# A change to a kernel

A Trainium2 kernel in Tile. Each change is traced through the code before it is run; then its result is given, and at the end why.

## The inputs

From the reference program:

~~~python
kernel_name = 'mk_recurrent_d1_jaxref_r8_1856e0'
~~~

The reference program's inputs, by name, type and shape:

~~~text
L0_attn_x: float32 [2, 1024, 512]
L0_attn_w_qkv: float32 [1536, 512]
L0_attn_b_qkv: float32 [1536]
L0_attn_w_out: float32 [512, 512]
L0_attn_b_out: float32 [512]
L0_ffn_w_gate: float32 [8, 170, 64]
L0_ffn_w_up: float32 [8, 170, 64]
L0_ffn_w_down: float32 [8, 64, 170]
~~~

## The kernel

This version passes the check below. Lines that stand in the diff are not repeated here, as marked.

~~~python
from contextlib import ExitStack
import numpy as np
import concourse.bass as bass
import concourse.tile as tile
from concourse import mybir
from concourse.masks import make_identity
from concourse._compat import with_exitstack
F32 = mybir.dt.float32
F32R = mybir.dt.float32r
BF16 = mybir.dt.bfloat16
AF = mybir.ActivationFunctionType
# ... lines 12 to 17 stand in the diff
H, HD = 32, 16
NG = H // 4
KD = D // P
C8, H8 = D // 8, 170
HID = 8 * H8
NM = (HID + P - 1) // P
# ... lines 24 to 29 stand in the diff
    for i in range(1, 8):
        s[0, i, i] = 1.0
        s[i, 0, i] = 1.0
        s[i, i, 0] = -1.0
    for a, b, c in _TRIPLES:
        for x, y, z in ((a, b, c), (b, c, a), (c, a, b)):
            s[x, y, z] = 1.0
            s[y, x, z] = -1.0
    terms = {}
    for (j, i, k), sign in s.items():
        assert (i, k) not in terms
        terms[i, k] = (j, sign)
    assert len(terms) == 64
    return terms
TERMS = octonion_terms()
@with_exitstack
def kernel_body(
    ctx: ExitStack,
    tc: tile.TileContext,
    x: bass.AP,
    wqk: bass.AP,
    wv: bass.AP,
    wo: bass.AP,
    bqk: bass.AP,
    bv: bass.AP,
    bo: bass.AP,
    wg: bass.AP,
    wu: bass.AP,
    wd: bass.AP,
    cmask: bass.AP,
    calibi: bass.AP,
    conehot: bass.AP,
    csel: bass.AP,
    out: bass.AP,
):
    nc = tc.nc
    const = ctx.enter_context(tc.tile_pool(name="const", bufs=1))
    ident = const.tile([P, P], F32, name="ident")
    make_identity(nc, ident)
    ones = const.tile([64, P], F32, name="ones")
    nc.gpsimd.memset(ones, 1.0)
# ... lines 71 to 77 stand in the diff
        mu = wpool.tile([P, KD, HID], F32R, name="mu")
        md = wpool.tile([P, NM, D], F32R, name="md")
        scale = {n: wpool.tile([P, 3], F32, name=f"sc_{n}") for n in "gud"}
        copies = [0]
        def signed_copy(dst, src, sign):
            n = copies[0] % 4
            copies[0] += 1
            if n == 1:
                nc.scalar.mul(dst, src, sign)
            elif n == 3:
                nc.gpsimd.tensor_scalar_mul(dst, src, sign)
            else:
                nc.vector.tensor_scalar_mul(dst, src, sign)
        with tc.tile_pool(name="prep", bufs=2) as prep, tc.tile_pool(
            name="xin", bufs=6
        ) as xin, tc.tile_pool(name="nat", bufs=1) as natp, tc.tile_pool(
            name="ps_tr", bufs=3, space=PSUM
        ) as ps_tr, tc.tile_pool(name="ps_sum", bufs=2, space=PSUM) as ps_sum:
            def load_weight(src, name):
                w = prep.tile([P, HID], F32, tag="w", name=f"w_{name}", bufs=3)
                nc.scalar.dma_start(out=w[0:64, :], in_=src)
                nc.scalar.dma_start(out=w[64:128, :], in_=src)
                return w
            def ternary(w, name):
                part = prep.tile([64, 1], F32, tag="part", name=f"part_{name}")
                nc.vector.tensor_reduce(
                    part, w[0:64, :], AX.X, ALU.add, apply_absolute_value=True
                )
                tot = ps_sum.tile([P, 1], F32, tag="tot", name=f"tot_{name}")
                nc.tensor.matmul(tot, lhsT=ones, rhs=part, start=True, stop=True)
                sc = scale[name]
                n = 1.0 / (64 * HID)
                nc.vector.tensor_scalar_mul(sc[:, 0:1], tot, n)
                nc.vector.tensor_scalar_mul(sc[:, 1:2], sc[:, 0:1], 0.5)
                nc.vector.tensor_scalar_mul(sc[:, 2:3], sc[:, 0:1], -0.5)
                q = prep.tile([P, HID], F32, tag="q", name=f"q_{name}")
                nc.vector.tensor_scalar(q, w, sc[:, 2:3], None, ALU.is_lt)
                nc.vector.scalar_tensor_tensor(w, w, sc[:, 1:2], q, ALU.is_gt, ALU.subtract)
            def expand_in(w, m):
                for kt in range(KD):
                    for k in range(8):
                        for r in range(2):
                            j, sign = TERMS[2 * kt + r, k]
                            signed_copy(
                                m[r * 64 : (r + 1) * 64, kt, k * H8 : (k + 1) * H8],
                                w[r * 64 : (r + 1) * 64, j * H8 : (j + 1) * H8],
                                sign,
                            )
            def expand_down(w):
                nat = natp.tile([P, 4, HID], F32, name="nat")
                for kp in range(4):
                    for r in range(2):
                        for i in range(8):
                            j, sign = TERMS[i, 2 * kp + r]
                            signed_copy(
                                nat[r * 64 : (r + 1) * 64, kp, i * H8 : (i + 1) * H8],
                                w[r * 64 : (r + 1) * 64, j * H8 : (j + 1) * H8],
                                sign,
                            )
                for mt in range(NM):
                    fs = min(P, HID - mt * P)
                    pt = ps_tr.tile([P, 512], F32, tag="tr", name=f"ptd_{mt}")
                    for kp in range(4):
                        nc.tensor.transpose(
                            pt[:fs, kp * P : (kp + 1) * P],
                            nat[:, kp, mt * P : mt * P + fs],
                            ident,
                        )
                    nc.scalar.copy(md[:fs, mt, :], pt[:fs, :])
            def layer_norm(t):
                xt = xin.tile([P, D], F32, tag="xt", name=f"xt_{t}")
                nc.sync.dma_start(out=xt, in_=x[t * P : (t + 1) * P, :])
                st = prep.tile([P, 6], F32, tag="st", name=f"st_{t}")
                nc.vector.bn_stats(st, xt)
                mv = prep.tile([P, 2], F32, tag="mv", name=f"mv_{t}")
                nc.vector.bn_aggr(mv, st)
                sd = prep.tile([P, 1], F32, tag="sd", name=f"sd_{t}")
                nc.scalar.activation(sd, mv[:, 1:2], AF.Sqrt, bias=eps)
                rs = prep.tile([P, 1], F32, tag="rs", name=f"rs_{t}")
                nc.vector.reciprocal(rs, sd)
                xn = xin.tile([P, D], F32, tag="xn", name=f"xn_{t}", bufs=3)
                nc.vector.tensor_scalar(xn, xt, mv[:, 0:1], rs, ALU.subtract, ALU.mult)
                pt = ps_tr.tile([P, KD, P], F32, tag="tr", name=f"ptx_{t}")
# ... lines 161 to 166 stand in the diff
            for t in range(4):
                layer_norm(t)
            ternary(wgt, "g")
            ternary(wut, "u")
            expand_in(wgt, mg)
            expand_in(wut, mu)
            for t in range(4, NT // P):
                layer_norm(t)
            ternary(wdt, "d")
            expand_down(wdt)
        with tc.tile_pool(name="xs", bufs=2) as xs, tc.tile_pool(
            name="hid", bufs=3
        ) as hid, tc.tile_pool(name="ps_g", bufs=2, space=PSUM) as ps_g, tc.tile_pool(
            name="ps_u", bufs=2, space=PSUM
        ) as ps_u, tc.tile_pool(name="ps_d", bufs=1, space=PSUM) as ps_d:
            NB = NT // 512
            halves, downs = {}, {}
            def split(tb):
                src = xnT[:, :, tb * 512 : (tb + 1) * 512]
                xh = xs.tile([P, KD, 512], F32R, tag="xh", name=f"xh_{tb}")
                xl = xs.tile([P, KD, 512], F32R, tag="xl", name=f"xl_{tb}")
                nc.gpsimd.tensor_copy(xh, src)
                nc.vector.tensor_tensor(xl, src, xh, ALU.subtract)
                halves[tb] = (xh, xl)
            def gate_up(tb, mt):
                fs = min(P, HID - mt * P)
                rows = slice(mt * P, mt * P + fs)
                pg = ps_g.tile([P, 512], F32, tag="pg", name=f"pg_{tb}_{mt}")
                pu = ps_u.tile([P, 512], F32, tag="pu", name=f"pu_{tb}_{mt}")
                for ps, m in ((pg, mg), (pu, mu)):
                    for kt in range(KD):
                        for n, part in enumerate(halves[tb]):
                            nc.tensor.matmul(
                                ps[:fs, :],
                                lhsT=m[:, kt, rows],
                                rhs=part[:, kt, :],
                                start=(kt == 0 and n == 0),
                                stop=(kt == KD - 1 and n == 1),
                            )
                sg = hid.tile([P, 512], F32, tag="sg", name=f"sg_{tb}_{mt}")
                nc.scalar.activation(sg[:fs, :], pg[:fs, :], AF.Silu, scale=scale["g"][:fs, 0:1])
                h = hid.tile([P, 512], F32, tag="h", name=f"h_{tb}_{mt}")
                nc.vector.scalar_tensor_tensor(
                    h[:fs, :], pu[:fs, :], scale["u"][:fs, 0:1], sg[:fs, :], ALU.mult, ALU.mult
                )
                hh = hid.tile([P, 512], F32R, tag="hh", name=f"hh_{tb}_{mt}")
                hl = hid.tile([P, 512], F32R, tag="hl", name=f"hl_{tb}_{mt}")
                nc.scalar.copy(hh[:fs, :], h[:fs, :])
                nc.gpsimd.tensor_tensor(hl[:fs, :], h[:fs, :], hh[:fs, :], ALU.subtract)
                downs[tb, mt] = (hh, hl)
            def down(tb, mt):
                fs = min(P, HID - mt * P)
                if mt == 0:
                    downs[tb] = [
                        ps_d.tile([P, 512], F32, tag=f"pd{st}", name=f"pd_{tb}_{st}")
                        for st in range(4)
                    ]
                parts = downs.pop((tb, mt))
                for st, pd in enumerate(downs[tb]):
                    for n, part in enumerate(parts):
                        nc.tensor.matmul(
                            pd,
                            lhsT=part[:fs, st * P : (st + 1) * P],
                            rhs=md[:fs, mt, :],
                            start=(mt == 0 and n == 0),
                            stop=(mt == NM - 1 and n == 1),
# ... lines 233 to 241 stand in the diff
                if mt == 4 and tb + 1 < NB:
                    split(tb + 1)
                gate_up(tb, mt)
                if n:
# ... lines 246 to 310 stand in the diff
                    ps[:, 0:256],
                    lhsT=xnT[:, c, b * S + kt * P : b * S + (kt + 1) * P],
                    rhs=wv_sb[:, c, hh * 256 : (hh + 1) * 256],
                    start=(c == 0),
# ... lines 315 to 522 stand in the diff
    pos = np.arange(1 - S, 1, dtype=np.float32)
    alibi = np.float32(4.0) * (slopes[:, None] * pos[None, :])
    onehot = np.zeros((H, NG, P), np.float32)
    for h in range(H):
        onehot[h, h // 4, 32 * (h % 4) + ROW_A] = 1.0
    mask = np.where(
        np.arange(512)[None, :] - 384 > np.arange(P)[:, None], np.float32(-BIG), np.float32(0.0)
    ).astype(np.float32)
    sel = np.zeros((P, 2, 4, HD), np.float32)
    for i in range(4):
        sel[32 * i + HD, 0, i, :] = 1.0
        for d in range(HD):
            sel[32 * i + d, 1, i, d] = 1.0
    return {
        "cmask": mask,
        "calibi": alibi.astype(np.float32),
        "conehot": onehot.reshape(H, NG * P),
        "csel": sel.reshape(P, 128),
    }
def _layout(i):
    a = {k: np.asarray(v) for k, v in i.items()}
    w, bias = a["L0_attn_w_qkv"], a["L0_attn_b_qkv"]
    wqk = np.zeros((NG, P, KD, 2, 4, 32), w.dtype)
    wqk[..., :HD] = w[: 2 * D].reshape(2, NG, 4, HD, KD, P).transpose(1, 5, 4, 0, 2, 3)
    bqk = np.zeros((4, 32, 2, NG), bias.dtype)
    bqk[:, :HD] = bias[: 2 * D].reshape(2, NG, 4, HD).transpose(2, 3, 0, 1)
    bqk[:, ROW_A, 0, :] = 1.0
    bqk[:, ROW_M, 1, :] = -1.0
    return {
        "x": a["L0_attn_x"].reshape(NT, D),
        "wqk": wqk.reshape(NG, P, KD * 2 * P),
        "wv": w[2 * D :].T,
        "wo": a["L0_attn_w_out"].T,
        "bqk": bqk.reshape(P, 2 * NG),
        "bv": bias[2 * D :],
        "bo": a["L0_attn_b_out"],
        "wg": a["L0_ffn_w_gate"].transpose(2, 0, 1).reshape(C8, HID),
        "wu": a["L0_ffn_w_up"].transpose(2, 0, 1).reshape(C8, HID),
        "wd": a["L0_ffn_w_down"].transpose(1, 0, 2).reshape(C8, HID),
        **_constants(),
    }
def kernel(**inputs):
    import concourse.bacc as bacc
    from concourse.bass_utils import run_bass_kernel_spmd as run
    nc = bacc.Bacc("TRN2", target_bir_lowering=False, num_devices=1)
    arrays, args = {}, []
    for name, v in _layout(inputs).items():
        v = np.ascontiguousarray(v)
        arrays[f"in_{name}_dram"] = v
        args.append(
            nc.dram_tensor(
                f"in_{name}_dram", v.shape, mybir.dt.from_np(v.dtype), kind="ExternalInput"
            ).ap()
        )
    args.append(nc.dram_tensor("out_0_dram", (NT, D), F32, kind="ExternalOutput").ap())
    with tile.TileContext(nc) as tc:
        kernel_body(tc, *args)
    r = run(nc, [arrays], core_ids=[0])
    return r.results[0]["out_0_dram"].reshape(B, S, D)
~~~

## The check

Each version is built for the chip and then run in the instruction-level simulator with its race detector on. The run must end, and the outputs must be finite and agree with the reference within bounds. A version can fail by a data race, a semaphore race, a deadlock, NaN or inf, wrong values, a read of memory that it has not written, or a refusal by the build. The simulator fills memory that was never written with NaN and refuses most reads of bytes that still belong to an earlier tile. Tile gives a tile its slot at its first write; tiles of one tag take their slots in the order in which the code first writes them, while other ready work may be reordered; a deadlock over slots is found when the kernel is built.

## Change 1, to the kernel above

~~~diff
--- before.py
+++ after.py
@@ -12,6 +12,7 @@
 ALU = mybir.AluOpType
 AX = mybir.AxisListType
 PSUM = bass.MemoryType.PSUM
+DRAM = bass.MemoryType.DRAM
 P = 128
 B, S, D = 2, 1024, 512
 NT = B * S
@@ -24,6 +25,7 @@
 EPS = 1e-5
 BIG = 1e30
 ROW_M, ROW_A = 16, 17
+NR = 68
 _TRIPLES = [(1, 2, 3), (1, 4, 5), (1, 7, 6), (2, 4, 6), (2, 5, 7), (3, 4, 7), (3, 6, 5)]
 def octonion_terms():
     s = {(0, 0, 0): 1.0}
@@ -71,7 +73,8 @@
     eps = const.tile([P, 1], F32, name="eps")
     nc.gpsimd.memset(eps, EPS)
     xnT = const.tile([P, KD, NT], F32, name="xnT")
-    gate = const.tile([P, NT // P, D], F32, name="gate")
+    dram = ctx.enter_context(tc.tile_pool(name="dram", bufs=1, space=DRAM))
+    gate = dram.tile([NT // P, P, D], F32, name="gate")
     with ExitStack() as ff:
         wpool = ff.enter_context(tc.tile_pool(name="ffw", bufs=1))
         mg = wpool.tile([P, KD, HID], F32R, name="mg")
@@ -161,6 +164,14 @@
                 for c in range(KD):
                     nc.tensor.transpose(pt[:, c, :], xn[:, c * P : (c + 1) * P], ident)
                 nc.scalar.copy(xnT[:, :, t * P : (t + 1) * P], pt)
+            al_dram = dram.tile([2, H, S], F32, name="al_dram")
+            al = natp.tile([H, S], F32, tag="al", name="al")
+            nc.scalar.dma_start(out=al, in_=calibi)
+            al2 = natp.tile([H, 2, S], F32R, tag="al2", name="al2")
+            nc.vector.tensor_copy(al2[:, 0, :], al)
+            nc.vector.tensor_tensor(al2[:, 1, :], al, al2[:, 0, :].bitcast(F32), ALU.subtract)
+            for n in range(2):
+                nc.sync.dma_start(out=al_dram[n], in_=al2[:, n, :].bitcast(F32))
             wgt = load_weight(wg, "g")
             wut = load_weight(wu, "u")
             wdt = load_weight(wd, "d")
@@ -233,9 +244,9 @@
                         )
                 if mt == NM - 1:
                     for st, pd in enumerate(downs[tb]):
-                        nc.scalar.activation(
-                            gate[:, tb * 4 + st, :], pd, AF.Silu, scale=scale["d"][:, 0:1]
-                        )
+                        ga = hid.tile([P, 512], F32, tag="ga", name=f"ga_{tb}_{st}", bufs=2)
+                        nc.scalar.activation(ga, pd, AF.Silu, scale=scale["d"][:, 0:1])
+                        nc.sync.dma_start(out=gate[tb * 4 + st], in_=ga)
             split(0)
             work = [(tb, mt) for tb in range(NB) for mt in range(NM)]
             for n, (tb, mt) in enumerate(work):
@@ -246,65 +257,73 @@
                     down(*work[n - 1])
             down(*work[-1])
     aw = ctx.enter_context(tc.tile_pool(name="aw", bufs=1))
-    wqp = ctx.enter_context(tc.tile_pool(name="wqp", bufs=2))
-    qkp = ctx.enter_context(tc.tile_pool(name="qkp", bufs=2))
+    wqp = ctx.enter_context(tc.tile_pool(name="wqp", bufs=1))
+    stg = ctx.enter_context(tc.tile_pool(name="stg", bufs=2))
     vp = ctx.enter_context(tc.tile_pool(name="vp", bufs=2))
-    pp = ctx.enter_context(tc.tile_pool(name="pp", bufs=7))
+    pp = ctx.enter_context(tc.tile_pool(name="pp", bufs=2))
     op = ctx.enter_context(tc.tile_pool(name="op", bufs=1))
     wk = ctx.enter_context(tc.tile_pool(name="wk", bufs=2))
-    ps_s = ctx.enter_context(tc.tile_pool(name="ps_s", bufs=4, space=PSUM))
-    ps_o = ctx.enter_context(tc.tile_pool(name="ps_o", bufs=2, space=PSUM))
+    spill = ctx.enter_context(tc.tile_pool(name="spill", bufs=2, space=DRAM))
+    ps_e = ctx.enter_context(tc.tile_pool(name="ps_e", bufs=3, space=PSUM))
+    ps_x = ctx.enter_context(tc.tile_pool(name="ps_x", bufs=2, space=PSUM))
+    ps_o = ctx.enter_context(tc.tile_pool(name="ps_o", bufs=1, space=PSUM))
     ps_m = ctx.enter_context(tc.tile_pool(name="ps_m", bufs=2, space=PSUM))
-    wq_tiles = {}
-    def load_wq(b, g):
-        t = wqp.tile([P, KD, 2 * P], F32, tag="wq", name=f"wq_{b}_{g}")
-        nc.sync.dma_start(out=t, in_=wqk[g].rearrange("p (k c) -> p k c", k=KD))
-        wq_tiles[b, g] = t
+    NP = NG // 2
+    VC = HD + 1
+    wq_raw, wq_tiles = {}, {}
+    def load_wq(gp):
+        t = wqp.tile([P, 2, KD, 2, 4, 32], F32, tag="wqr", name=f"wqr_{gp[0]}_{gp[1]}")
+        for n in range(2):
+            nc.sync.dma_start(
+                out=t[:, n].rearrange("p k w h e -> p (k w h e)"), in_=wqk[2 * gp[1] + n]
+            )
+        wq_raw[gp] = t
+    def compact_wq(gp):
+        t = wq_raw.pop(gp)
+        w = wqp.tile([P, KD, 2, P], F32, tag="wq", name=f"wq_{gp[0]}_{gp[1]}")
+        for n in range(2):
+            for k in range(KD):
+                nc.gpsimd.tensor_copy(
+                    w[:, k, :, n * 64 : (n + 1) * 64].rearrange("p w (h d) -> p w h d", d=HD),
+                    t[:, n, k, :, :, 0:HD],
+                )
+        wq_tiles[gp] = w
     wv_sb = aw.tile([P, KD, D], F32, name="wv_sb")
     nc.scalar.dma_start(out=wv_sb, in_=wv.rearrange("(k p) n -> p k n", p=P))
-    bqk_sb = aw.tile([P, 2 * NG], F32, name="bqk_sb")
-    nc.sync.dma_start(out=bqk_sb, in_=bqk)
+    load_wq((0, 0))
+    bqk_sb = aw.tile([P, 2, NP], F32, name="bqk_sb")
+    for n in range(2):
+        for i in range(4):
+            nc.scalar.dma_start(
+                out=bqk_sb[n * 64 + i * HD : n * 64 + (i + 1) * HD, :, :],
+                in_=bqk[i * 32 : i * 32 + HD, :].rearrange(
+                    "d (w g n) -> d w g n", w=2, n=2
+                )[:, :, :, n],
+            )
     bv_sb = aw.tile([P, D], F32, name="bv_sb")
     nc.sync.dma_start(out=bv_sb, in_=bv.partition_broadcast(P))
-    load_wq(0, 0)
-    alibi = aw.tile([H, S], F32, name="alibi")
-    nc.scalar.dma_start(out=alibi, in_=calibi)
-    onehot = aw.tile([H, NG * P], F32, name="onehot")
-    nc.scalar.dma_start(out=onehot, in_=conehot)
     mask = aw.tile([P, 512], F32, name="mask")
     nc.scalar.dma_start(out=mask, in_=cmask)
-    sel = aw.tile([P, 128], F32, name="sel")
-    nc.scalar.dma_start(out=sel, in_=csel)
     bo_sb = aw.tile([P, D], F32, name="bo_sb")
     nc.sync.dma_start(out=bo_sb, in_=bo.partition_broadcast(P))
     wo_sb = aw.tile([P, KD, D], F32, name="wo_sb")
     nc.scalar.dma_start(out=wo_sb, in_=wo.rearrange("(k p) n -> p k n", p=P))
-    ident16 = aw.tile([P, P], BF16, name="ident16")
-    make_identity(nc, ident16)
-    mask16 = aw.tile([P, P], BF16, name="mask16")
-    nc.gpsimd.memset(mask16, 0.0)
-    nc.gpsimd.affine_select(
-        out=mask16,
-        in_=mask16,
-        pattern=[[1, P]],
-        compare_op=ALU.is_ge,
-        fill=-BIG,
-        base=0,
-        channel_multiplier=-1,
-    )
-    rowmax = []
+    q_stack, k_stack = [], []
     for n in range(2):
-        t = aw.tile([P, 4, P], F32, name=f"rowmax{n}")
-        nc.gpsimd.memset(t, 0.0)
-        rowmax.append(t)
-    v_tiles, qk_tiles, o_tiles = {}, {}, {}
+        q = aw.tile([P, 4, S], F32R, name=f"q_stack{n}")
+        nc.gpsimd.memset(q[64:66].bitcast(F32), 1.0)
+        q_stack.append(q)
+        k = aw.tile([P, 4, S], F32R, name=f"k_stack{n}")
+        nc.gpsimd.memset(k[64:68].bitcast(F32), -1.0)
+        k_stack.append(k)
+    v_tiles, o_tiles, parts = {}, {}, {}
     def v_steps(b, hh):
-        v = vp.tile([P, 8, 16, 32], F32, tag="v", name=f"v_{b}_{hh}")
-        v_tiles[b, hh] = v
         def clear():
-            nc.gpsimd.memset(v, 0.0)
-            nc.gpsimd.memset(v[:, :, :, HD : HD + 1], 1.0)
+            v = vp.tile([P, 8, 16 * VC + 16], F32, tag="v", name=f"v_{b}_{hh}")
+            v_tiles[b, hh] = v
+            nc.gpsimd.memset(v, 1.0)
         def project(kt):
+            v = v_tiles[b, hh]
             ps = ps_m.tile([P, 512], F32, tag="m", name=f"pv_{b}_{hh}_{kt}")
             for c in range(KD):
                 nc.tensor.matmul(
@@ -315,208 +334,299 @@
                     stop=(c == KD - 1),
                 )
             nc.vector.tensor_tensor(
-                v[:, kt, :, 0:HD],
+                v[:, kt, 0 : 16 * VC].rearrange("p (h e) -> p h e", e=VC)[:, :, 0:HD],
                 ps[:, 0:256].rearrange("p (h d) -> p h d", d=HD),
                 bv_sb[:, hh * 256 : (hh + 1) * 256].rearrange("p (h d) -> p h d", d=HD),
                 ALU.add,
             )
         return [clear] + [lambda kt=kt: project(kt) for kt in range(8)]
-    def qk_steps(b, g):
-        wq = wq_tiles.pop((b, g))
-        qT = qkp.tile([P, S], F32, tag="qT", name=f"qT_{b}_{g}")
-        kT = qkp.tile([P, S], F32, tag="kT", name=f"kT_{b}_{g}")
-        qk_tiles[b, g] = (qT, kT)
-        def project(c, which, dst):
-            ps = ps_m.tile([P, 512], F32, tag="m", name=f"pqk_{b}_{g}_{which}_{c}")
+    def qk_steps(b, gp):
+        def project(which, c):
+            if which == 0 and c == 0:
+                compact_wq((b, gp))
+                parts[b, gp] = [
+                    spill.tile([2, P, S], F32, tag=f"sp{w}", name=f"sp_{b}_{gp}_{w}")
+                    for w in range(2)
+                ]
+                n = b * NP + gp + 1
+                if n < B * NP:
+                    load_wq((n // NP, n % NP))
+            w = wq_tiles[b, gp]
+            ps = ps_m.tile([P, 512], F32, tag="m", name=f"pqk_{b}_{gp}_{which}_{c}")
             for kt in range(KD):
                 nc.tensor.matmul(
                     ps,
-                    lhsT=wq[:, kt, which * P : (which + 1) * P],
+                    lhsT=w[:, kt, which, :],
                     rhs=xnT[:, kt, b * S + c * 512 : b * S + (c + 1) * 512],
                     start=(kt == 0),
-                    stop=(which == 0 and kt == KD - 1),
-                )
-            if which == 1:
-                nc.tensor.matmul(
-                    ps,
-                    lhsT=onehot[:, g * P : (g + 1) * P],
-                    rhs=alibi[:, c * 512 : (c + 1) * 512],
-                    start=False,
-                    stop=True,
-                )
-            col = which * NG + g
-            nc.scalar.activation(
-                dst[:, c * 512 : (c + 1) * 512],
-                ps,
-                AF.Identity,
-                bias=bqk_sb[:, col : col + 1],
-            )
-        return [
-            lambda c=c, w=w, d=d: project(c, w, d)
-            for c in range(2)
-            for w, d in ((1, kT), (0, qT))
-        ]
-    def max_steps(b, g, qc, par):
-        qT, kT = qk_tiles[b, g]
-        mx = rowmax[par]
-        part = wk.tile([P, 16], F32, tag="part", name=f"mp_{b}_{g}_{qc}")
-        def step(tl, c):
+                    stop=(kt == KD - 1),
+                )
+            bias = bqk_sb[:, which, gp : gp + 1]
+            st = stg.tile([P, 2, 512], F32R, tag="st", name=f"st_{b}_{gp}_{which}_{c}")
+            nc.scalar.activation(st[:, 0, :], ps, AF.Identity, bias=bias)
+            nc.vector.scalar_tensor_tensor(
+                st[:, 1, :], ps, bias, st[:, 0, :].bitcast(F32), ALU.add, ALU.subtract
+            )
+            nc.sync.dma_start(
+                out=parts[b, gp][which][:, :, c * 512 : (c + 1) * 512].rearrange(
+                    "l p n -> p l n"
+                ),
+                in_=st.bitcast(F32),
+            )
+        return [lambda w=w, c=c: project(w, c) for w in range(2) for c in range(2)]
+    def fill_steps(b, g):
+        n = (b * NG + g) % 2
+        def step():
+            q, k = parts[b, g // 2]
+            lo = (g % 2) * 64
+            def heads(t, l):
+                return t[l, lo : lo + 64, :].rearrange("(h d) n -> d h n", d=HD)
+            for r in range(4):
+                rows = slice(r * HD, (r + 1) * HD)
+                nc.sync.dma_start(out=q_stack[n][rows].bitcast(F32), in_=heads(q, r // 2))
+                nc.sync.dma_start(out=k_stack[n][rows].bitcast(F32), in_=heads(k, r % 2))
+            nc.sync.dma_start(
+                out=k_stack[n][64:66].bitcast(F32), in_=al_dram[:, 4 * g : 4 * g + 4, :]
+            )
+        return [step]
+    def max_steps(b, g, qc):
+        q, k = q_stack[(b * NG + g) % 2], k_stack[(b * NG + g) % 2]
+        tiles = {}
+        def begin():
+            tiles["mx"] = wk.tile([P, 4, 4], F32, tag="mx", name=f"mx_{b}_{g}_{qc}")
+            tiles["part"] = wk.tile([P, 16], F32, tag="part", name=f"mp_{b}_{g}_{qc}")
+        def step(tl, i, c):
+            if (tl, i, c) == (0, 0, 0):
+                begin()
             t = 4 * qc + tl
             n = 512 if c < qc else (tl + 1) * P
-            pss = []
-            for i in range(4):
-                r = slice(32 * i, 32 * i + 32)
-                ps = ps_s.tile([P, 512], F32, tag="s", name=f"s1_{b}_{g}_{t}_{c}_{i}")
-                nc.tensor.matmul(
-                    ps[:, :n],
-                    lhsT=qT[r, t * P : (t + 1) * P],
-                    rhs=kT[r, c * 512 : c * 512 + n],
-                    start=True,
-                    stop=True,
-                )
-                pss.append(ps)
-            for i, ps in enumerate(pss):
-                pm = part[:, tl * 4 + i : tl * 4 + i + 1]
-                if c < qc:
-                    nc.vector.tensor_reduce(pm, ps, AX.X, ALU.max)
-                    continue
-                scr = wk.tile([P, 512], F32, tag="scr", name=f"scr_{b}_{g}_{t}_{i}")
-                nc.vector.tensor_tensor_reduce(
-                    out=scr[:, :n],
-                    in0=ps[:, :n],
-                    in1=mask[:, 512 - n : 512],
-                    scale=1.0,
-                    scalar=pm if qc else -3.0e38,
-                    op0=ALU.add,
-                    op1=ALU.max,
-                    accum_out=mx[:, tl, 32 * i + ROW_M : 32 * i + ROW_M + 1],
-                )
-        def place():
+            ps = ps_x.tile([P, 512], F32, tag="x", name=f"s1_{b}_{g}_{t}_{c}_{i}")
+            nc.tensor.matmul(
+                ps[:, :n],
+                lhsT=q[0:66, i, t * P : (t + 1) * P],
+                rhs=k[0:66, i, c * 512 : c * 512 + n],
+                start=True,
+                stop=True,
+            )
+            pm = tiles["part"][:, tl * 4 + i : tl * 4 + i + 1]
+            if c < qc:
+                nc.vector.tensor_reduce(pm, ps, AX.X, ALU.max)
+                return
+            scr = wk.tile([P, 512], F32, tag="scr", name=f"scr_{b}_{g}_{t}_{i}", bufs=1)
+            nc.vector.tensor_tensor_reduce(
+                out=scr[:, :n],
+                in0=ps[:, :n],
+                in1=mask[:, 512 - n : 512],
+                scale=1.0,
+                scalar=pm if qc else -3.0e38,
+                op0=ALU.add,
+                op1=ALU.max,
+                accum_out=tiles["mx"][:, tl, i : i + 1],
+            )
+        return [
+            lambda tl=tl, i=i, c=c: step(tl, i, c)
+            for tl in range(4)
+            for c in range(qc + 1)
+            for i in range(4)
+        ], tiles
+    def place_steps(b, g, qc, tiles):
+        q = q_stack[(b * NG + g) % 2]
+        def split():
+            mx = tiles["mx"]
+            rm = wk.tile([P, 4, 4, 2], F32, tag="rm", name=f"rm_{b}_{g}_{qc}")
+            tiles["rm"] = rm
+            nc.vector.tensor_copy(rm[:, :, :, 0].bitcast(F32R), mx)
+            nc.vector.tensor_tensor(rm[:, :, :, 1], mx, rm[:, :, :, 0], ALU.subtract)
+        def turn():
             ps = ps_m.tile([P, 512], F32, tag="m", name=f"pm_{b}_{g}_{qc}")
             for tl in range(4):
-                nc.tensor.transpose(ps[:, tl * P : (tl + 1) * P], mx[:, tl, :], ident)
-            cols = slice(qc * 512, (qc + 1) * 512)
-            nc.vector.tensor_tensor(qT[:, cols], ps, qT[:, cols], ALU.add)
-        return [
-            lambda tl=tl, c=c: step(tl, c) for tl in range(4) for c in range(qc + 1)
-        ] + [place]
-    def attend_steps(b, g, qc):
-        qT, kT = qk_tiles[b, g]
-        v = v_tiles[b, g // 4]
-        if (g, qc) == (0, 0):
-            o_tiles[b] = op.tile([P, KD, S], F32, tag="oT", name=f"oT_{b}")
-        oT = o_tiles[b]
-        po = ps_o.tile([P, 512], F32, tag="po", name=f"po_{b}_{g}_{qc}")
+                nc.tensor.transpose(
+                    ps[0:8, tl * P : (tl + 1) * P],
+                    tiles["rm"][:, tl].rearrange("p h l -> p (h l)"),
+                    ident,
+                )
+            mr = wk.tile([8, 512], F32R, tag="mr", name=f"mr_{b}_{g}_{qc}")
+            nc.scalar.copy(mr, ps[0:8, :])
+            for i in range(4):
+                nc.sync.dma_start(
+                    out=q[66:68, i, qc * 512 : (qc + 1) * 512].bitcast(F32),
+                    in_=mr[2 * i : 2 * i + 2, :].bitcast(F32),
+                )
+        return split, turn
+    def attend_steps(b, g, qc, late):
+        n = (b * NG + g) % 2
+        q, k = q_stack[n], k_stack[n]
         last = 4 * qc + 3
-        probs = {}
-        def scores(kt):
+        tiles = {}
+        def scores(kt, i):
+            if i == 0:
+                tiles[kt] = pp.tile([P, 4, 512], F32, tag="p", name=f"p_{b}_{g}_{qc}_{kt}")
             n0 = max(0, kt * P - qc * 512)
-            n = 512 - n0
-            pss = []
+            w = 512 - n0
+            ps = ps_e.tile([P, 512], F32, tag="e", name=f"s2_{b}_{g}_{qc}_{kt}_{i}")
+            nc.tensor.matmul(
+                ps[:, :w],
+                lhsT=k[0:NR, i, kt * P : (kt + 1) * P],
+                rhs=q[0:NR, i, qc * 512 + n0 : (qc + 1) * 512],
+                start=True,
+                stop=True,
+            )
+            nc.scalar.activation(tiles[kt][:, i, :w], ps[:, :w], AF.Exp, scale=0.25)
+        def causal(kt):
+            nc.gpsimd.affine_select(
+                out=tiles[kt][:, :, 0:P],
+                in_=tiles[kt][:, :, 0:P],
+                pattern=[[0, 4], [1, P]],
+                compare_op=ALU.is_ge,
+                fill=0.0,
+                base=0,
+                channel_multiplier=-1,
+            )
+        def values(kt):
+            if kt == 0:
+                tiles["po"] = ps_o.tile([P, 512], F32, tag="po", name=f"po_{b}_{g}_{qc}")
+            n0 = max(0, kt * P - qc * 512)
+            v = v_tiles[b, g // 4]
+            pr = tiles.pop(kt)
             for i in range(4):
-                r = slice(32 * i, 32 * i + 32)
-                ps = ps_s.tile([P, 512], F32, tag="s", name=f"s2_{b}_{g}_{qc}_{kt}_{i}")
+                h = (g % 4) * 4 + i
                 nc.tensor.matmul(
-                    ps[:, :n],
-                    lhsT=kT[r, kt * P : (kt + 1) * P],
-                    rhs=qT[r, qc * 512 + n0 : (qc + 1) * 512],
-                    start=True,
-                    stop=(kt < 4 * qc),
-                )
-                pss.append(ps)
-            if kt >= 4 * qc:
-                for ps in pss:
-                    nc.tensor.matmul(
-                        ps[:, 0:P], lhsT=ident16, rhs=mask16, start=False, stop=True
-                    )
-            probs[kt] = (n0, [])
-            for i, ps in enumerate(pss):
-                pr = pp.tile([P, 512], F32, tag="p", name=f"p_{b}_{g}_{qc}_{kt}_{i}")
-                nc.scalar.activation(pr[:, :n], ps[:, :n], AF.Exp, scale=0.25)
-                probs[kt][1].append(pr)
-        def values(kt):
-            n0, prs = probs.pop(kt)
-            for i, pr in enumerate(prs):
-                nc.tensor.matmul(
-                    po[32 * i : 32 * i + 32, n0:512],
-                    lhsT=v[:, kt, (g % 4) * 4 + i, :],
-                    rhs=pr[:, : 512 - n0],
+                    tiles["po"][32 * i : 32 * i + 32, n0:512],
+                    lhsT=v[:, kt, h * VC : h * VC + 32],
+                    rhs=pr[:, i, : 512 - n0],
                     start=(kt == 0),
                     stop=(kt == last),
                 )
-        def step(kt):
-            if kt <= last:
-                scores(kt)
-            if kt > 0:
-                values(kt - 1)
-        def finish():
-            rows = slice((g % 2) * 64, (g % 2) * 64 + 64)
-            posb = wk.tile([P, 512], F32, tag="posb", name=f"posb_{b}_{g}_{qc}")
-            nc.scalar.copy(posb, po)
-            pl = ps_m.tile([P, 512], F32, tag="m", name=f"pl_{b}_{g}_{qc}")
-            pc = ps_m.tile([P, 512], F32, tag="m", name=f"pc_{b}_{g}_{qc}")
-            nc.tensor.matmul(pl[rows, :], lhsT=sel[:, 0:64], rhs=posb, start=True, stop=True)
-            nc.tensor.matmul(pc[rows, :], lhsT=sel[:, 64:128], rhs=posb, start=True, stop=True)
-            rl = wk.tile([P, 512], F32, tag="rl", name=f"rl_{b}_{g}_{qc}")
-            nc.vector.reciprocal(rl[rows, :], pl[rows, :])
+        def copy_out():
+            posb = wk.tile([P, 512], F32, tag="posb", name=f"posb_{b}_{g}_{qc}", bufs=1)
+            nc.scalar.copy(posb, tiles["po"])
+            tiles["posb"] = posb
+        def normalise():
+            if (g, qc) == (0, 0):
+                o_tiles[b] = op.tile([P, S // P, D], F32, tag="o", name=f"o_{b}")
+            pt = ps_m.tile([P, 4, 4, 32], F32, tag="m", name=f"pt_{b}_{g}_{qc}")
+            for tl in range(4):
+                nc.tensor.transpose(
+                    pt[:, tl, :, :].rearrange("p h e -> p (h e)"),
+                    tiles["posb"][:, tl * P : (tl + 1) * P],
+                    ident,
+                )
+            rl = wk.tile([P, 4, 4, 1], F32, tag="rl", name=f"rl_{b}_{g}_{qc}")
+            nc.vector.reciprocal(rl, pt[:, :, :, HD : HD + 1])
             nc.vector.tensor_tensor(
-                oT[rows, g // 2, qc * 512 : (qc + 1) * 512],
-                pc[rows, :],
-                rl[rows, :],
+                o_tiles[b][:, 4 * qc : 4 * qc + 4, g * 64 : (g + 1) * 64].rearrange(
+                    "p t (h d) -> p t h d", d=HD
+                ),
+                pt[:, :, :, 0:HD],
+                rl.to_broadcast([P, 4, 4, HD]),
                 ALU.mult,
             )
-        return [lambda kt=kt: step(kt) for kt in range(last + 2)] + [finish]
+        def drain():
+            steps, late[:] = list(late), []
+            for s in steps:
+                s()
+        steps = []
+        for kt in range(last + 1):
+            for i in range(4):
+                steps.append(lambda kt=kt, i=i: scores(kt, i))
+            if kt >= 4 * qc:
+                steps.append(lambda kt=kt: causal(kt))
+            if kt == 0:
+                steps.append(drain)
+            else:
+                steps.append(lambda kt=kt: values(kt - 1))
+        def leave():
+            late.append(lambda: values(last))
+            late.append(copy_out)
+            late.append(normalise)
+        return steps + [leave]
     def out_steps(b):
-        oT = o_tiles[b]
+        turned = {}
+        def turn(t):
+            pt = ps_m.tile([P, 512], F32, tag="m", name=f"pot_{b}_{t}")
+            for c in range(KD):
+                nc.tensor.transpose(
+                    pt[:, c * P : (c + 1) * P], o_tiles[b][:, t, c * P : (c + 1) * P], ident
+                )
+            oT = wk.tile([P, KD, P], F32, tag="oT", name=f"oT_{b}_{t}")
+            nc.scalar.copy(oT.rearrange("p c q -> p (c q)"), pt)
+            turned[t] = oT
         def step(t):
+            if t == 0:
+                turn(0)
+            if t + 1 < S // P:
+                turn(t + 1)
+            oT = turned.pop(t)
             n = b * (S // P) + t
-            xt = wk.tile([P, D], F32, tag="xr", name=f"xr_{n}")
+            xt = wk.tile([P, D], F32, tag="xr", name=f"xr_{n}", bufs=1)
             nc.sync.dma_start(out=xt, in_=x[n * P : (n + 1) * P, :])
+            ga = wk.tile([P, D], F32, tag="ga", name=f"gi_{n}", bufs=1)
+            nc.sync.dma_start(out=ga, in_=gate[n])
             ps = ps_m.tile([P, 512], F32, tag="m", name=f"pout_{n}")
             for c in range(KD):
                 nc.tensor.matmul(
                     ps,
-                    lhsT=oT[:, c, t * P : (t + 1) * P],
+                    lhsT=oT[:, c, :],
                     rhs=wo_sb[:, c, :],
                     start=(c == 0),
                     stop=(c == KD - 1),
                 )
-            y = wk.tile([P, D], F32, tag="y", name=f"y_{n}")
+            y = wk.tile([P, D], F32, tag="y", name=f"y_{n}", bufs=1)
             nc.vector.tensor_tensor(y, ps, bo_sb, ALU.add)
-            nc.gpsimd.tensor_tensor(y, y, gate[:, n, :], ALU.mult)
+            nc.gpsimd.tensor_tensor(y, y, ga, ALU.mult)
             nc.gpsimd.tensor_tensor(y, y, xt, ALU.add)
             nc.sync.dma_start(out=out[n * P : (n + 1) * P, :], in_=y)
         return [lambda t=t: step(t) for t in range(S // P)]
-    def interleave(a, b):
-        na, nb = len(a), len(b)
-        ia = ib = 0
-        while ia < na or ib < nb:
-            if ib >= nb or (ia < na and ia * nb <= ib * na):
-                a[ia]()
-                ia += 1
-            else:
-                b[ib]()
-                ib += 1
-    units = [(b, g) for b in range(B) for g in range(NG)]
-    pending = []
-    par = 0
-    for u, (b, g) in enumerate(units):
-        for qc in range(2):
-            ahead = []
-            if qc == 0:
-                if g % 4 == 0:
-                    ahead += v_steps(b, g // 4)
-                ahead += qk_steps(b, g)
-            elif u + 1 < len(units):
-                ahead.append(lambda n=units[u + 1]: load_wq(*n))
-            ahead += max_steps(b, g, qc, par)
-            par ^= 1
-            interleave(ahead, pending)
-            pending = attend_steps(b, g, qc)
-            if (g, qc) == (NG - 1, 1):
-                pending += out_steps(b)
-    for step in pending:
-        step()
+    def merge(*lists):
+        keyed = []
+        for n, (steps, end) in enumerate(lists):
+            for k, s in enumerate(steps):
+                keyed.append(((k + 0.5) / len(steps) * end, n, k, s))
+        for _, _, _, s in sorted(keyed, key=lambda e: e[:3]):
+            s()
+    units = [(b, g, qc) for b in range(B) for g in range(NG) for qc in range(2)]
+    NU = len(units)
+    fillers = {u: [] for u in range(-1, NU)}
+    def spread(steps, first, last):
+        first, last = max(first, -1), max(last, -1)
+        for k, s in enumerate(steps):
+            fillers[first + k * (last - first + 1) // len(steps)].append(s)
+    for b in range(B):
+        for hh in range(2):
+            u = b * 2 * NG + hh * NG
+            spread(v_steps(b, hh), u - 8, u - 1)
+        for gp in range(NP):
+            u = b * 2 * NG + 4 * gp
+            spread(qk_steps(b, gp), u - 6, u - 3)
+        for g in range(NG):
+            u = 2 * (b * NG + g)
+            spread(fill_steps(b, g), u - 2, u - 2)
+        if b + 1 < B:
+            u = (b + 1) * 2 * NG
+            spread(out_steps(b), u + 1, u + 4)
+    for s in fillers[-1]:
+        s()
+    late = []
+    m, tiles = max_steps(*units[0])
+    for s in m:
+        s()
+    for s in place_steps(*units[0], tiles):
+        s()
+    for u in range(NU):
+        m, place = [], ()
+        if u + 1 < NU:
+            m, tiles = max_steps(*units[u + 1])
+            split, turn = place_steps(*units[u + 1], tiles)
+            place = (split, lambda: None, lambda: None, turn)
+        merge(
+            (attend_steps(*units[u], late), 1.0),
+            (m + list(place), 0.8),
+            (fillers[u], 1.0),
+        )
+    for s in late:
+        s()
+    for s in out_steps(B - 1):
+        s()
 def _constants():
     m = np.arange(1, H + 1, dtype=np.float32) * np.float32(8 / H)
     slopes = (np.float32(1.0) / np.power(np.float32(2.0), m)).astype(np.float32)
~~~

### Trace

1. Hunks in order.
   - `DRAM` and `NR = 68` are new names.
   - `gate` becomes a DRAM tile `[16,128,512]`.
   - `al`/`al2` (natp, SBUF) and `al_dram` are new.
   - The FFN result goes through `ga` (hid, 2 slots) to `gate`.
   - Pools: `wqp` 1, `stg` 2, `pp` 2, `op` 1, `spill` 2 (DRAM). PSUM pools: `ps_e` 3, `ps_x` 2, `ps_o` 1, `ps_m` 2.
   - Weights are compacted to pairs of groups. `bqk_sb` becomes `[P,2,4]`. `q_stack`/`k_stack` are two each, `[P,4,S]` F32R.
   - `v` becomes `[P,8,288]`.
   - The q/k projections spill to DRAM and are refilled. Row maxima go by DMA to rows 66:68.
   - `o_tiles` become `[P,8,512]`, tag "o". The out phase turns them with tag "m".
   - The driver is rewritten with `late`, `fillers` and `merge`.

2. PSUM: 3+2+1+2 = 8 banks. `pt` `[P,4,4,32]` is 2048 B, one bank. This fits exactly.

3. SBUF in the attention phase, bytes per partition.
   - const: 512+512+32+32768 = 33824.
   - aw: wv 8192, bqk 32, bv/mask/bo 6144, wo 8192, stacks 4×16384 = 65536, together 88096.
   - wqp 8192+4096 = 12288; stg 8192; vp 2×9216 = 18432; pp 16384; op 16384.
   - wk: mx 128, part 128, scr 2048, rm 256, mr 4096, posb 2048, rl 128, oT 4096, xr/ga/y 6144, together 19072.
   - Total 212672 against about 208 KiB. It fits, but only just. In the FFN phase `gate` frees 32 KiB, far more than `ga` takes.

4. Are the contraction rows right? `rows = r*HD`; q takes `r // 2`, k takes `r % 2`, so the pairs are hi·hi, hi·lo, lo·hi, lo·lo. Rows 64:66 are q = 1 against the two alibi halves. Rows 66:68 are q = max halves against k = -1. The memset of `k_stack[64:68]` precedes the alibi fill of 64:66. The first pass reads `0:66` and the second `0:68`, so `q[66:68]` is needed only after `turn`. `rm` is `[P,tl,i,l]`, flattened to row 2i+l, and `mr[2*i:2*i+2]` matches. The values and their writers are right.

5. Bias and weight indices: bqk column w*8+2*gp+n is "(w g n)" with n = 2, and destination rows n*64+i*16 match the compacted columns. `heads` takes 64 rows as (h d) from `lo = (g%2)*64`. Both agree.

6. `v` width: h = 15 reads 255..287 of 288. Column 16 of each head stays 1.0, and the later columns are neighbours or 1.0, all finite. `normalise` reads only 0:16 and 16 of each 32, so the extra rows are harmless.

7. Slots of tag "p": `pp` has 2. At unit start the last tile of the previous unit is live and kt = 0 takes the other; `drain` runs `values(last)` before kt = 1 is written. `po` with one bank: `copy_out` in `drain` precedes the new `values(0)`. Both close.

8. Slots of tag "v": the clear of v(1,1) is in `fillers[16]`, whose list is [clear, project(0), qk, fill], so its key is 0.125. The drain of unit 16 is step index 5 of 25, key 0.22. The memset therefore stands in the code before the last read of v(0,1), made by unit 15's `values(last)`. Does that lock? That read needs `p`, written in unit 15, and `po`, already held; neither waits for the new `v`. The memset simply waits for the PE. No cycle.

9. Tag "o" has one slot: `op` with `bufs=1`. Writers and readers of o_0: the last write is `normalise` of unit 15, run in unit 16's drain. The readers are `turn(t)` in `out_steps(0)`, from `spread(out_steps(b), u + 1, u + 4)` with u = 16. That puts t = 0,1 in unit 17, t = 2,3 in 18, t = 4,5 in 19 and t = 6,7 in 20. `turn(7)` is called by step t = 6, so o_0 is read until unit 20.

10. First write of o_1: unit 16 is (b=1, g=0, qc=0). Its `normalise` is put on `late` by `leave` and runs in unit 17's drain, where `(g, qc) == (0, 0)` makes o_1 and the multiply writes it. The slot is free only after `turn(7)`, three units further on. Can that wait be met by reordering?

11. The multiply reads `pt`, tag "m", in `ps_m` with 2 slots. Unit 16's `pt` is filled by four transposes and cannot be released before the multiply has run, so slot A is held. "m" tiles coming after it in unit 17 can use slot B in turn, such as `pm`, q/k projections and the out tiles `pot`/`pout` for the first t.

12. Unit 18's drain runs `normalise` of unit 17. Its `pt` takes slot B, and its multiply also writes o_1, which has no slot. Slot B is now held as well.

13. By the end of unit 17, steps t = 0 and 1 have called at most `turn(0)`, `turn(1)` and `turn(2)`. `turn(4)` to `turn(7)` come from steps t = 3 to 6. Those of units 19 and 20 certainly stand after unit 18's drain in the code. Each needs `pot`, tag "m". Tiles of one tag are first written in code order, so no later `pot` can pass unit 17's `pt`.

14. The cycle: o_1's slot waits for `turn(7)` to read o_0; `turn(7)` waits for an "m" slot; both "m" slots wait for multiplies into o_1. Moving other ready work forward does not free either slot. Could unit 17's `pt` wait instead? Then the "m" tiles behind it, `pot_0_7` included, still wait in order. The cycle holds on every schedule.

15. Other places. `spill` lies in DRAM, so it takes no SBUF or PSUM; a pair's projections start six units before its use, and fills of earlier pairs are two units ahead. `wq` with one slot: `compact_wq` of the next pair follows the last projection of the previous one. `q_stack` alternates by g, and a fill at u-2 can stand before the late `values` of the unit before; that read touches no stack. No second fault there.

16. The arithmetic, indices, banks and space stand up, space narrowly. The certain fault is the overlap of `out_steps(0)` with `normalise` of b = 1 over the single "o" slot, closed into a cycle by the two "m" banks. The build's slot allocation is expected to find it as a deadlock. What remains against this is a refusal met earlier while tracing, for example of the F32R bitcast operands, for which no line gives evidence.

Verdict before the run: it deadlocks (chance of passing: 4 in 100).

### Result

The version deadlocked.

~~~text
DeadlockException: Deadlock detected!
Tile o_1_6738 (needed by I-6746, InstTensorTensor from kernel.py::516) is waiting for a slot of tag 'o' of pool 'op' (bufs=1); all of that tag's slots are held by o_0_2829.
Tile wq_1_3_8239 (needed by I-8240, InstTensorCopy from kernel.py::286) is waiting for a slot of tag 'wq' of pool 'wqp' (bufs=1); all of that tag's slots are held by wq_1_2_7228.
Tile pot_0_4_7107 (needed by I-7108, InstMatmult from kernel.py::548) is waiting for a slot of tag 'm' of pool 'ps_m' (bufs=2); all of that tag's slots are held by pt_1_0_0_6739, pt_1_0_1_7082.
Tile xr_4_7348 (needed by I-7349, InstDMACopy from kernel.py::562) is waiting for a slot of tag 'xr' of pool 'wk' (bufs=1); all of that tag's slots are held by xr_3_7114.
Tile gi_4_7350 (needed by I-7351, InstDMACopy from kernel.py::564) is waiting for a slot of tag 'ga' of pool 'wk' (bufs=1); all of that tag's slots are held by gi_3_7116.
Tile rm_1_2_1_7813 (needed by I-7814, InstTensorCopy from kernel.py::438) is waiting for a slot of tag 'rm' of pool 'wk' (bufs=2); all of that tag's slots are held by rm_1_1_1_7255, rm_1_2_0_7520.
If the tiles on a line above must be live at the same time, raise bufs= for their tag or give some of them another tag.
  line 688, in kernel: with tile.TileContext(nc) as tc:
~~~

## Trying a fix

Steps 9 to 14 found this: o_1 waits for o_0, pt_1_0_0 and pt_1_0_1 hold both "m" slots, and pot_0_4 waits behind them. The wq, xr, ga and rm lines follow from work stalled there. Every turn must stand between the drains of units 16 and 17.

~~~diff
--- before.py
+++ after.py
@@ -602,7 +602,7 @@
             u = 2 * (b * NG + g)
             spread(fill_steps(b, g), u - 2, u - 2)
-        if b + 1 < B:
-            u = (b + 1) * 2 * NG
-            spread(out_steps(b), u + 1, u + 4)
+    for b in range(B - 1):
+        u = (b + 1) * 2 * NG
+        spread(out_steps(b), u, u)
     for s in fillers[-1]:
         s()
~~~

fillers[16] becomes four earlier steps and then eight out steps, with keys from 4.5/12 = 0.375. The drain that completes o_0 has key 5.5/25 = 0.22, and o_1 is first written in unit 17, so both orders hold. No space is added. The v clear and project(0) now precede the drain, but values(last) needs neither their slot nor an "m" slot. A race or value fault hidden by the deadlock remains the main risk. Chance of passing: 80 in 100.

The patched version produced NaN or inf.

~~~text
NonfiniteError: dt.float32@s2_0_0_0_0_0_2583_set:[[512, 128], [1, 512]]_acted has 267 nonfinite elements, 0.40740966796875%
~~~

### A second try, on top of the first

The deadlock is gone, so the first cause and patch held. A value fault that it hid now shows. The message names s2_0_0_0_0_0, the scores of unit 0, kt = 0, head 0: 267 of 65536 values, 0.4074 percent. Change 1 dropped the ident16/mask16 matmul and zeroes the future keys with affine_select only after AF.Exp. Head 0 has slope 2^-0.25 = 0.841, and scale=0.25 cancels the alibi factor 4. A key d places after its query thus gains about 0.841·d over the row maximum, and exp overflows near 88.7, from d = 106. Those distances hold 22·23/2 = 253 pairs, with the q·k terms likely moving the rest. The mask must come before exp. mask[:, 384:512] times ident gives it without new space; every diagonal tile passes through this line.

~~~diff
--- before.py
+++ after.py
@@ -470,6 +470,10 @@
                 rhs=q[0:NR, i, qc * 512 + n0 : (qc + 1) * 512],
                 start=True,
-                stop=True,
-            )
+                stop=(kt < 4 * qc),
+            )
+            if kt >= 4 * qc:
+                nc.tensor.matmul(
+                    ps[:, 0:P], lhsT=mask[:, 384:512], rhs=ident, start=False, stop=True
+                )
             nc.scalar.activation(tiles[kt][:, i, :w], ps[:, :w], AF.Exp, scale=0.25)
         def causal(kt):
~~~

The product at [key, query] is mask[query, 384 + key], which is -BIG exactly where the key is later, so exp gives zero there and affine_select writes zero again. The other 384 columns are untouched. No slot or byte is added, and the start and stop flags match those of the old kernel. Risks are an F32 matmul closing an F32R group, and a race or value error further on that this stop hid. Chance of passing: 82 in 100.

The patched version passed the check.

The run confirms both repairs together under the check (the patched version was not run on a chip). The deadlock is cured, giving up the spread of `out_steps(0)` over four units. The mask matmul really removes the inf, which `affine_select` would have overwritten by the code; that select is now redundant. By the code the output would have been the same without this second patch; it meets the check's demand that intermediate results be finite too, and it brings back a mask matmul such as the change had dropped.

"Every turn must stand between the drains" is false on both sides: `turn(0)` to `turn(3)` could follow unit 15's drain, and a turn may also follow unit 17's drain as long as it precedes unit 18's, which takes the second "m" slot. In the deadlocked version `turn(0)` to `turn(3)` stood after unit 17's drain and got their slots; `pot_0_4`, the first after unit 18's drain, did not. "The other 384 columns" holds only for the first diagonal tile; later ones have 256, 128 or none. The `v` clear already preceded the drain.

## Why change 1 failed

The slot rule is Tile's, stated with the check: a first write waits until its tag's slot is released, and tiles of one tag are first written in code order. The readers of a single-slot tile must therefore be able to finish without what the next tile's waiting writers hold. Before the change `out_steps(b)` stood at the end of `pending`, and that list was run out before any `finish` step of the next batch could write its `oT`.

The second fault falls under the check's own rule on NaN and inf, which in this run stopped at the `AF.Exp` result and not only at the output. A causal mask placed after exp leaves exp to work on future keys, which the row maximum does not cover. Before the change the `ident16`/`mask16` matmul put -BIG into the diagonal scores before `AF.Exp`.

The build of the failing version stops during ordering, so there is no program.

The trace in hindsight. Steps 9 to 14 decided the deadlock and hold, with `pot_0_4` as the tile that stops. The space total recounts to 212672 bytes, just below the limit of about 208 KiB.

Step 6 says h = 15 "reads 255..287 of 288"; the slice `h * VC : h * VC + 32` covers 32 columns, 255 to 286. It does not affect the verdict.

Step 16 says that the arithmetic stands up. The run of the first patch refutes that: the trace followed rows and indices but not the size of the scores that reach `AF.Exp` before the causal select. No refusal by the build came. The `wq` wait in the message does not contradict step 15, as it likely follows from the block; in the patched version it is gone although `wqp` is unchanged.

To carry over. When a tag's last free slot must be reused, as with this single-slot tile across batches, and the old tile's readers are spread over later units, find the unit of the last reader and the unit of the next first write, then check whether the blocked writers hold slots, of PSUM or SBUF, that the readers need. When a mask moves behind an exp, bound what the exp then receives in the masked part.
